# A change to a kernel

A Trainium2 kernel in raw Bass. Each change is traced through the code before it is run; then its result is given, and at the end why.

## The inputs

From the reference program:

~~~python
kernel_name = 'mk_seq_postln_d1_jaxref_r8_fe7d10'
~~~

The reference program's inputs, by name, type and shape:

~~~text
L0_attn_x: float32 [2, 1024, 128]
L0_attn_W_in: float32 [128, 512]
L0_attn_conv_w: float32 [256, 1, 4]
L0_attn_conv_b: float32 [256]
L0_attn_W_x: float32 [256, 32]
L0_attn_W_dt: float32 [256, 256]
L0_attn_b_dt: float32 [256]
L0_attn_A_log: float32 [16]
L0_attn_D: float32 [256]
L0_attn_W_out: float32 [256, 128]
L0_ffn_w_g: float32 [128, 8]
L0_ffn_c_fc: float32 [8, 128, 512]
L0_ffn_c_proj: float32 [8, 512, 128]
~~~

## The kernel

This version passes the check below. Parts that the changes do not touch are left out, as marked.

~~~python
from contextlib import ExitStack
import numpy as np
import concourse.bass as bass
from concourse import mybir
from concourse.alu_op_type import AluOpType as ALU
F32 = mybir.dt.float32
BF16 = mybir.dt.bfloat16
U32 = mybir.dt.uint32
ACT = mybir.ActivationFunctionType
AX = mybir.AxisListType
P = 128
BATCH, SEQ, D_MODEL = 2, 1024, 128
D_INNER, D_STATE, D_CONV = 256, 16, 4
TOKENS = BATCH * SEQ
DT = D_INNER // P
CH = 512
NCH = SEQ // CH
NQ = TOKENS // CH
TILES = TOKENS // P
TPC = CH // P
PAD = D_CONV - 1
N_EXP, TOP_K, D_HID = 8, 2, 512
# ... lines 23 to 35 left out
HALF = CAPACITY // 2
ROW_SETS = 4
RUNS = TOP_K * TILES
EPS = 1e-05
GROUPS = NQ
WIDE = D_MODEL + N_EXP
LAST = NQ * D_STATE - 1
# ... lines 43 to 48 stand in the diff
    def up(self, k=1):
        self.n += k
        return self.n
def layer_program(nc, x, W_in, channel_values, conv_rows, W_x, W_dt, A_log, W_out, w_g, c_fc, c_proj, out):
    with ExitStack() as ctx:
        def sb(name, shape, dt=F32):
            return ctx.enter_context(nc.sbuf_tensor(name, shape, dt))
        def sem(name):
            return ctx.enter_context(nc.semaphore(name))
# ... lines 58 to 60 left out
        w_in_sb = sb("w_in_sb", [P, 2 * D_INNER])
# ... lines 62 to 64 left out
        conv_w_sb = channel_sb[:, :, 0:D_CONV]
        conv_b_sb, b_dt_sb, d_sb = (channel_sb[:, :, D_CONV + k] for k in range(3))
        a_log_sb = sb("a_log_sb", [P, D_STATE])
        a_exp = sb("a_exp", [P, D_STATE])
        a_neg = sb("a_neg", [P, D_STATE])
        w_x_sb = sb("w_x_sb", [P, DT, 2 * D_STATE])
        w_x4 = sb("w_x4", [P, DT, 4, 2 * D_STATE])
        w_dt_sb = sb("w_dt_sb", [P, DT, D_INNER])
        w_out_sb = sb("w_out_sb", [P, DT, D_MODEL])
        w_out_t = sb("w_out_t", [P, DT, P])
        w_cat = sb("w_cat", [P, DT, WIDE])
        center = sb("center", [P, WIDE])
        w_g_sb = sb("w_g_sb", [P, N_EXP])
        ident = sb("ident", [P, P])
        diag_d = sb("diag_d", [P, DT, P])
        pick = sb("pick", [P, 2 * D_STATE], BF16)
        selector = sb("selector", [P, D_STATE, P], BF16)
# ... lines 82 to 85 left out
        KEEP_AT, OFFSET_AT = N_EXP, N_EXP + TOP_K * N_EXP * (1 + TPC)
        route_values = sb("route_values", [P, OFFSET_AT + TOP_K * TPC])
        def route_parts(values):
            return (values[:, 0:N_EXP], values[:, KEEP_AT:OFFSET_AT],
                    values[:, OFFSET_AT:OFFSET_AT + TOP_K * TPC].rearrange("p (k j) -> p k j", k=TOP_K))
        blank = sb("blank", [P, SLOTS // P // CLEARS, ROW])
# ... lines 92 to 98 stand in the diff
        u = sb("u", [P, DT, TOKENS])
        dt = sb("dt", [P, 2, DT, CH])
        dtu = sb("dtu", [P, 2, DT, CH])
        bc_sb = sb("bc_sb", [P, CH])
        bc_parts = sb("bc_parts", [P, TOKENS], BF16)
# ... lines 104 to 106 left out
        soft = sb("soft", [P, DT, CH])
        drive = sb("drive", [P, 2, DT, CH])
        state = sb("state", [P, RING, DT, CH])
# ... lines 110 to 157 left out
        psum = ctx.enter_context(nc.psum_tensor("psum", [P, 8, CH], F32))
        Y_BANK, B_BANK, A_BANK = 0, 2, 4
        W_BANKS = [6, 7, B_BANK]
# ... lines 161 to 165 left out
        RANKS_AT, RANKS = 2 * WIDE, (TOP_K + 1) * N_EXP * TPC
# ... lines 167 to 172 left out
        def x_of(q, k=PAD):
            b, c = divmod(q, NCH)
            return x_chan[:, b, c * CH + k:(c + 1) * CH + k]
# ... lines 176 to 181 stand in the diff
        conv_rows_loaded = sem("conv_rows_loaded")
        w_conv_made = sem("w_conv_made")
        w_mid_loaded = sem("w_mid_loaded")
# ... lines 185 to 200 stand in the diff
        soft_ready = sem("soft_ready")
# ... lines 202 to 204 left out
        w_taken = [sem(f"w_taken{i}") for i in range(3)]
        first_bc_taken = sem("first_bc_taken")
        bc_split = sem("bc_split")
        pick_made = sem("pick_made")
        w_x4_ready = sem("w_x4_ready")
        selector_ready = sem("selector_ready")
# ... lines 211 to 226 stand in the diff
        last_product_ready = sem("last_product_ready")
# ... lines 228 to 272 left out
        block = ctx.enter_context(nc.Block())
# ... lines 274 to 298 stand in the diff
                 {n: [n - 2] for n in range(4, D_STATE)} | LATE, {n: [n - 2] for n in range(9, D_STATE)} | LATER][q] for q in range(NQ)]
        @block.sync
        def _(sp):
# ... lines 302 to 308 stand in the diff
            blank_results = result_rows.rearrange("(g p r) d -> g p (r d)", g=CLEARS, p=P)
            def clear(g):
                sp.dma_start(blank_slots[g], blank[:, :, :].rearrange("p r d -> p (r d)")).then_inc(rows_cleared, 16)
                sp.dma_start(blank_results[g], zeros[:, :]).then_inc(rows_cleared, 16)
# ... lines 313 to 379 left out
        def _(pe):
            pe.wait_ge(ident_made, 2)
            def turn_x(q):
                pe.wait_ge(x_loaded[q], 16)
                if q >= 2:
                    pe.wait_ge(x_chan_ready[q - 2], 1)
# ... lines 386 to 397 stand in the diff
                b, c = divmod(q, NCH)
                for j in range(2):
                    t = PAD + c * CH + (2 * half + j) * P
                    last = nc.tensor.matmul(psum[:, bank, j * D_INNER:(j + 1) * D_INNER], x_chan[:, b, t:t + P], w_in_sb[:, D_INNER:],
                                            start=True, stop=True)
                return last
            def project_bc(q, bank):
                pe.wait_ge(u_ready, DT * (q + 1))
                for k in range(DT):
                    last = nc.tensor.matmul(psum[:, bank, :], w_x4[:, k, :, :].rearrange("p a b -> p (a b)"),
                                            u[:, k, q * CH:(q + 1) * CH], start=(k == 0), stop=(k == DT - 1))
                return last
            def project_dt(q, r, bank):
                for k in range(DT):
# ... lines 412 to 444 stand in the diff
                        nc.tensor.matmul(psum[:, Y_BANK + d, :], diag_d[:, d, :], u[:, d, q * CH:(q + 1) * CH],
# ... lines 446 to 475 left out
            def add_last():
                i = LAST % PRODUCTS
                for d in (1, 0):
# ... lines 479 to 482 left out
                    nc.tensor.matmul(psum[:, Y_BANK + d, :], ident[:, :], product[:, i, d, :],
                                     start=False, stop=True, skip_group_check=True).then_inc(summed, 1)
            def job_bank(name):
# ... lines 486 to 491 stand in the diff
                project_bc(q, bank).then_inc(made, 1)
            def dt_job(q, r):
                bank, made = job_bank(f"dt{q}{'ab'[r]}")
                project_dt(q, r, bank).then_inc(made, 1)
            def conv_job(q, d, taps):
                bank, made = job_bank(f"conv{q}{'ab'[d]}")
                for k in taps:
                    last = nc.tensor.matmul(psum[:, bank, :], w_conv[:, k, d * P:(d + 1) * P], x_of(q, k),
                                            start=(k == 0), stop=(k == D_CONV - 1))
                if D_CONV - 1 in taps:
                    last.then_inc(made, 1)
# ... lines 503 to 518 stand in the diff
                for j in range(2 * pair, 2 * pair + 2):
                    for k in range(DT):
                        nc.tensor.matmul(out_tile(q, j), y_chan[:, k, j * P:(j + 1) * P], w_cat[:, k, :], start=(k == 0), stop=False)
                    t = PAD + c * CH + j * P
                    last = nc.tensor.matmul(out_tile(q, j), x_chan[:, b, t:t + P], center[:, :], start=False, stop=True)
# ... lines 524 to 541 left out
            def count_choices(q):
                bank, made = job_bank(f"rank{q}")
                pe.wait_ge(chosen_ready, q + 1)
                at = ranks_psum(q)
# ... lines 546 to 548 left out
                nc.tensor.matmul(at[:, 1], minus_ones[:, :], marks_sum[:, 1, :, 0:TPC], start=False, stop=True)
                nc.tensor.matmul(at[:, 2], upto[:, :], marks[:, 1, :, 1:], start=True, stop=False)
# ... lines 551 to 602 stand in the diff
                        conv_job(3, 0, range(2 * (n - 9), 2 * (n - 8)))
                    if n == RANK[q]:
# ... lines 605 to 610 stand in the diff
# ... lines 611 to 674 left out
# ... lines 675 to 680 stand in the diff
            act.dma_start(w_dt_sb[:, :, :], W_dt.rearrange("(t p) m -> p t m", p=P)).then_inc(w_mid_loaded, 16)
# ... lines 682 to 721 stand in the diff
                return nc.scalar.activation(dt[:, q % 2, d, :], rows, ACT.Relu, bias=b_dt_sb[:, d:d + 1])
            act.wait_ge(act_step, step.up())
# ... lines 724 to 744 stand in the diff
                q, n = divmod(U, D_STATE)
                if q % NCH == 0:
                    act.wait_ge(scanned, DT * (U + 1))
                    nc.scalar.activation(carry[:, n, :], state[:, U % RING, :, CH - 1], ACT.Copy).then_inc(carried, 1)
            def job_made(name):
                bank, before = JOB[name]
                act.wait_ge(w_made[bank], before + 1)
                return psum[:, W_BANKS[bank], :], w_taken[bank]
# ... lines 753 to 759 left out
            def take_dt_job(q, d):
                rows, taken = job_made(f"dt{q}{'ab'[d]}")
                if d == 0:
# ... lines 763 to 769 stand in the diff
                act.wait_ge(act_step, step.n)
                nc.scalar.activation(soft[:, :, :], soft[:, :, :], ACT.Exp, scale=-1.0).then_inc(act_step, 1)
# ... lines 772 to 775 left out
            def take_conv(q, d):
                rows, taken = job_made(f"conv{q}{'ab'[d]}")
                nc.scalar.activation(u[:, d, q * CH:(q + 1) * CH], rows, ACT.Identity, bias=conv_b_sb[:, d:d + 1]).then_inc(taken, 1)
            def take_z(q, half):
                rows, taken = job_made(f"z{q}{'ab'[half]}")
                to = z_last[:, half, :] if q == NQ - 1 else z_tok[:, TPC * q + 2 * half:TPC * q + 2 * half + 2, :].rearrange("p j m -> p (j m)")
                nc.scalar.activation(to, rows, ACT.Copy).then_inc(taken, 1)
# ... lines 783 to 785 left out
            def silu_u(q):
                for d in "ab":
                    job_taken(f"conv{q}{d}")
                part = u[:, :, q * CH:(q + 1) * CH]
                nc.scalar.activation(part, part, ACT.Silu).then_inc(u_ready, DT)
            def silu_z(q):
                for half in "ab":
# ... lines 793 to 802 stand in the diff
                tiles = slice(TPC * q + 2 * pair, TPC * q + 2 * pair + 2)
                nc.scalar.activation(x1[:, tiles, :], rows[:, 0:2 * WIDE].rearrange("p (j m) -> p j m", m=WIDE)[:, :, 0:D_MODEL],
                                     ACT.Copy).then_inc(taken, 1)
# ... lines 806 to 830 left out
            def copy_sent(q):
                act.wait_ge(x1_ready, TPC * (q + 1))
                tiles = slice(TPC * q, TPC * (q + 1))
                nc.scalar.activation(sent[:, 1, tiles, 0:D_MODEL], sent[:, 0, tiles, 0:D_MODEL], ACT.Copy).then_inc(sent_copied, 1)
# ... lines 835 to 875 stand in the diff
                        carry_marks(q)
                    if n == SORT[q]:
# ... lines 878 to 884 left out
                    if n == EXPS[q]:
                        exponents(q - 1)
# ... lines 887 to 897 stand in the diff
# ... lines 898 to 932 left out
        def _(gp):
# ... lines 934 to 938 left out
            nc.gpsimd.memset(pick[:, :], 0.0).then_inc(gp_step, 1)
            for base in (0, 64, 96):
# ... lines 941 to 946 stand in the diff
            for d in range(DT):
# ... lines 948 to 954 stand in the diff
            gp.wait_ge(gp_step, step.up())
# ... lines 956 to 1006 left out
            def chain(ins):
                ins.then_inc(gp_step, 1)
                gp.wait_ge(gp_step, step.up())
# ... lines 1010 to 1049 left out
                                      oob_is_err=False).then_inc(seconds_sent if k else firsts_sent, 16)
# ... lines 1051 to 1067 stand in the diff
                        score(q - 1)
                    if n == ADD[q]:
# ... lines 1070 to 1072 left out
                    if q == 1 and n == PLACE[q]:
                        gp.wait_ge(rows_cleared, 16 * 2 * CLEARS)
# ... lines 1075 to 1082 stand in the diff
                for i in range(2):
# ... lines 1084 to 1093 left out
            for g in range(GROUPS):
                tiles = slice(TPC * g, TPC * (g + 1))
                gp.wait_ge(results_loaded[0][g], 16)
                nc.gpsimd.tensor_tensor(final[:, tiles, :], x1[:, tiles, :], results[:, tiles, :], ALU.add).then_inc(first_added, 1)
# ... lines 1098 to 1104 stand in the diff
                dve.wait_ge(dve_step, step.up())
# ... lines 1106 to 1137 stand in the diff
                    dve.wait_ge(dtu_ready, DT * (q + 1))
                dve.wait_ge(b_spread, U + 1)
                if U >= 2:
                    dve.wait_ge(scanned, DT * (U - 1))
                nc.vector.tensor_tensor(drive[:, U % 2, :, :], dtu[:, q % 2, :, :],
# ... lines 1143 to 1149 stand in the diff
                    reused = U - RING
                    if (reused // D_STATE) % NCH == 0:
                        dve.wait_ge(carried, reused // (NCH * D_STATE) * D_STATE + reused % D_STATE + 1)
                before = 0.0
# ... lines 1154 to 1160 stand in the diff
                dve.wait_ge(summed, DT * D_STATE * (q + 1))
                part = z_tok[:, TPC * q:TPC * (q + 1), :].rearrange("p j m -> p (j m)")
                nc.vector.tensor_tensor(part, part, psum[:, Y_BANK:Y_BANK + 2, :].rearrange("p a b -> p (a b)"), ALU.mult).then_inc(gated, 2)
# ... lines 1164 to 1266 left out
            def place_weights(q):
                bank, _ = JOB[f"rank{q}"]
                tiles = slice(TPC * q, TPC * (q + 1))
# ... lines 1270 to 1277 stand in the diff
            drives(0)
            for U in range(LAST + 1):
# ... lines 1280 to 1402 left out
~~~

## The check

Each version is built for the chip and then run in the instruction-level simulator with its race detector on. The run must end, and the outputs must be finite and agree with the reference within bounds. A version can fail by a data race, a semaphore race, a deadlock, NaN or inf, wrong values, a read of memory that it has not written, or a refusal by the build. The simulator fills memory that was never written with NaN and refuses most reads of bytes that still belong to an earlier tile.

## Change 1, to the kernel above

~~~diff
--- before.py
+++ after.py
@@ -43,6 +43,10 @@
 RING = 3
 PRODUCTS = 4
 C_SLOTS, C_PAIR = 4, 2
+PAUSES = (30, 60)
+FAR = tuple(U + 2 for U in PAUSES)
+def near(U):
+    return U - sum(m < U for m in FAR)
 class Tally:
     def __init__(self):
         self.n = 0
@@ -92,7 +96,6 @@
         zeros = sb("zeros", [P, RESULTS // P // CLEARS * D_MODEL])
         x_tok = sb("x_tok", [P, TILES, D_MODEL])
         x_chan = sb("x_chan", [P, BATCH, PAD + SEQ])
-        x_in = sb("x_in", [P, DT, PAD + NCH * CH])
         z_tok = sb("z_tok", [P, TILES - TPC, D_INNER])
         z_last = sb("z_last", [P, DT, CH])
         y_chan = sb("y_chan", [P, DT, CH])
@@ -176,6 +179,7 @@
         ident_made = sem("ident_made")
         consts_made = sem("consts_made")
         pads_made = sem("pads_made")
+        w_in_x_loaded = sem("w_in_x_loaded")
         x_loaded = [sem(f"x_loaded{q}") for q in range(NQ)]
         w_in_loaded = sem("w_in_loaded")
         vectors_loaded = sem("vectors_loaded")
@@ -185,16 +189,16 @@
         w_late_loaded = sem("w_late_loaded")
         x_turned = sem("x_turned")
         x_chan_ready = [sem(f"x_chan_ready{q}") for q in range(NQ)]
-        in_projected = [sem(f"in_projected{q}") for q in range(NCH)]
-        z_projected = [sem(f"z_projected{q}") for q in range(NCH)]
-        x_in_ready = sem("x_in_ready")
+        in_projected = sem("in_projected")
+        z_projected = sem("z_projected")
         z_ready = sem("z_ready")
         conv_done = sem("conv_done")
         u_ready = sem("u_ready")
         bc_projected = sem("bc_projected")
         dt_projected = sem("dt_projected")
         bc_rows_ready = sem("bc_rows_ready")
-        first_parts_ready = sem("first_parts_ready")
+        first_abs = sem("first_abs")
+        first_relu = sem("first_relu")
         c_stored = sem("c_stored")
         c_loaded = [sem(f"c_loaded{i}") for i in range(C_SLOTS)]
         bc_taken = sem("bc_taken")
@@ -211,16 +215,14 @@
         a_ready = sem("a_ready")
         diag_ready = sem("diag_ready")
         center_made = sem("center_made")
-        w_out_turned = sem("w_out_turned")
         w_out_t_ready = sem("w_out_t_ready")
-        w_cat_made = sem("w_cat_made")
-        w_cat_ready = sem("w_cat_ready")
         dve_step = sem("dve_step")
         act_step = sem("act_step")
         gp_step = sem("gp_step")
         b_spread = sem("b_spread")
         drive_ready = sem("drive_ready")
         decay_ready = sem("decay_ready")
+        far_decay_ready = sem("far_decay_ready")
         scanned = sem("scanned")
         carried = sem("carried")
         product_ready = sem("product_ready")
@@ -274,25 +276,27 @@
         x_rows = x.rearrange("b (j p) d -> p (b j) d", p=P)
         out_rows = out.rearrange("b (j p) d -> p (b j) d", p=P)
         LAST_BANKS = [[0, 1, 6, 7, 2], [3, 4, 5, 0, 1]]
-        JOBS = [("bc1", 0), ("dt1a", 1), ("dt1b", 0), ("conv2a", 1), ("conv2b", 0), ("z2a", 1), ("z2b", 0), ("z3a", 1), ("z3b", 0),
+        JOBS = [("conv1a", 0), ("conv1b", 1), ("z1a", 0), ("z1b", 1), ("bc1", 0), ("dt1a", 1), ("dt1b", 0), ("conv2a", 1), ("conv2b", 0),
+                ("z2a", 1), ("z2b", 0), ("wout", 1), ("wcat", 0),
                 ("bc2", 1), ("dt2a", 0), ("dt2b", 1), ("y0a", 0), ("y0b", 1), ("out0a", 0), ("out0b", 1), ("conv3a", 0), ("rank0", 1),
                 ("conv3b", 0),
                 ("bc3", 1), ("dt3a", 0), ("dt3b", 1), ("y1a", 0), ("y1b", 1), ("out1a", 0), ("out1b", 1), ("rank1", 1),
-                ("y2a", 0), ("y2b", 1), ("out2a", 0), ("out2b", 1), ("rank2", 1),
+                ("y2a", 0), ("y2b", 1), ("out2a", 0), ("out2b", 1), ("z3a", 0), ("rank2", 1), ("z3b", 0),
                 ("out3a", 0), ("out3b", 1), ("rank3", 2)]
+        BEHIND_FAR = {"bc3": FAR[0], "dt3a": FAR[0], "out3a": FAR[1], "out3b": FAR[1]}
         JOB = {name: (bank, sum(b == bank for _, b in JOBS[:k])) for k, (name, bank) in enumerate(JOBS)}
         GATE = [0, 2, 2, 2]
-        TURN = [0, 4, 4, 3]
-        OUT = [0, 6, 6, 5]
-        SORT = [0, 8, 8, 7]
-        MARK = [0, 9, 9, 8]
-        SQUARE = [0, 9, 9, 8]
-        RANK = [0, 10, 10, 9]
-        SCORE = [0, 10, 10, 9]
-        EXPS = [0, 11, 11, 10]
-        ADD = [0, 11, 11, 10]
-        SHARE = [0, 12, 12, 11]
-        PLACE = [0, 13, 13, 12]
+        TURN = [None, (4, 4), (4, 5), (3, 3)]
+        OUT = [0, 6, 7, 5]
+        SORT = [0, 8, 9, 7]
+        MARK = [0, 9, 10, 8]
+        SQUARE = [0, 9, 10, 8]
+        RANK = [0, 10, 11, 9]
+        SCORE = [0, 10, 11, 9]
+        EXPS = [0, 11, 12, 10]
+        ADD = [0, 11, 12, 10]
+        SHARE = [0, 12, 13, 11]
+        PLACE = [0, 13, 14, 12]
         LATE = {3: [0, 1]}
         LATER = {3: [], 4: [0], 5: [1], 6: [2], 7: [3, 4], 8: [5, 6]}
         SUMS = [[{n: [n - 2] for n in range(2, D_STATE)}, {n: [n - 2] for n in range(4, D_STATE)} | LATE,
@@ -302,7 +306,7 @@
             for q in range(NQ):
                 sp.dma_start(x_tok[:, TPC * q:TPC * (q + 1), :], x_rows[:, TPC * q:TPC * (q + 1), :]).then_inc(x_loaded[q], 16)
                 if q == 0:
-                    sp.dma_start(w_in_sb[:, :], W_in).then_inc(w_in_loaded, 16)
+                    sp.dma_start(w_in_sb[:, D_INNER:], W_in[:, D_INNER:]).then_inc(w_in_loaded, 16)
             sp.dma_start(w_out_sb[:, :, :], W_out.rearrange("(t p) m -> p t m", p=P)).then_inc(w_late_loaded, 16)
             sp.dma_start(w_g_sb[:, :], w_g).then_inc(w_late_loaded, 16)
             blank_slots = slot_rows.rearrange("(g p r) d -> g p (r d)", g=CLEARS, p=P)
@@ -386,12 +390,11 @@
                 for j in range(TPC):
                     last = nc.tensor.transpose(psum[:, W_BANKS[q % 2], j * P:(j + 1) * P], x_tok[:, TPC * q + j, :], ident[:, :])
                 last.then_inc(x_turned, 1)
-            X_BANKS, Z_BANKS = [Y_BANK, A_BANK], [B_BANK, Y_BANK]
-            def project_x(q):
-                pe.wait_ge(x_chan_ready[q], 1)
+            Z_BANK, BC_BANK = B_BANK, B_BANK + 1
+            def project_x():
+                pe.wait_ge(x_chan_ready[0], 1)
                 for d in range(DT):
-                    nc.tensor.matmul(psum[:, X_BANKS[q] + d, :], w_in_sb[:, d * P:(d + 1) * P], x_of(q),
-                                     start=True, stop=True).then_inc(in_projected[q], 1)
+                    nc.tensor.matmul(psum[:, Y_BANK + d, :], w_in_sb[:, d * P:(d + 1) * P], x_of(0), start=True, stop=True).then_inc(in_projected, 1)
             def project_z(q, half, bank):
                 if q == NQ - 1:
                     return nc.tensor.matmul(psum[:, bank, :], w_in_sb[:, (DT + half) * P:(DT + half + 1) * P], x_of(q), start=True, stop=True)
@@ -412,33 +415,33 @@
                     last = nc.tensor.matmul(psum[:, bank, :], w_dt_sb[:, k, r * P:(r + 1) * P],
                                             u[:, k, q * CH:(q + 1) * CH], start=(k == 0), stop=(k == DT - 1))
                 return last
-            for _ in range(10):
-                nc.tensor.transpose(psum[:, Y_BANK, 0:P], ident[:, :], ident[:, :])
+            for _ in range(5):
+                nc.tensor.matmul(psum[:, Y_BANK, 0:P], ident[:, :], ident[:, :], start=True, stop=True)
             turn_x(0)
+            pe.wait_ge(w_in_x_loaded, 16)
+            project_x()
             pe.wait_ge(w_in_loaded, 16)
-            project_x(0)
+            for half in range(2):
+                project_z(0, half, Z_BANK + half).then_inc(z_projected, 1)
             turn_x(1)
-            for d in range(DT):
-                project_z(0, d, Z_BANKS[0] + d).then_inc(z_projected[0], 1)
-            project_x(1)
-            turn_x(2)
-            pe.wait_ge(x_in_ready, DT)
-            for d in range(DT):
-                project_z(1, d, Z_BANKS[1] + d).then_inc(z_projected[1], 1)
+            pe.wait_ge(w_x4_ready, 1)
+            for k in range(DT):
+                pe.wait_ge(u_ready, k + 1)
+                if k == 0:
+                    pe.wait_ge(z_ready, DT)
+                part = u[:, k, 0:CH]
+                for r in range(DT):
+                    last = nc.tensor.matmul(psum[:, A_BANK + r, :], w_dt_sb[:, k, r * P:(r + 1) * P], part, start=(k == 0), stop=(k == DT - 1))
+                    if k:
+                        last.then_inc(dt_projected, 1)
+                    if r == 0:
+                        last = nc.tensor.matmul(psum[:, BC_BANK, :], w_x4[:, k, :, :].rearrange("p a b -> p (a b)"), part,
+                                                start=(k == 0), stop=(k == DT - 1))
+                        if k:
+                            last.then_inc(bc_projected, 1)
+                if k == 0:
+                    turn_x(2)
             turn_x(3)
-            pe.wait_ge(w_x4_ready, 1)
-            pe.wait_ge(x_chan_ready[2], 1)
-            project_bc(0, W_BANKS[0]).then_inc(bc_projected, 1)
-            pe.wait_ge(x_in_ready, DT * NCH)
-            for r in range(DT):
-                project_dt(0, r, A_BANK + r).then_inc(dt_projected, 1)
-            pe.wait_ge(w_late_loaded, 32)
-            pe.wait_ge(center_made, 1)
-            pe.wait_ge(x_chan_ready[NQ - 1], 1)
-            for k in range(DT):
-                nc.tensor.transpose(psum[:, W_BANKS[1], k * P:(k + 1) * P], w_out_sb[:, k, :], ident[:, :])
-            nc.tensor.matmul(psum[:, W_BANKS[1], DT * P:DT * P + N_EXP], center[:, 0:D_MODEL], w_g_sb[:, :],
-                             start=True, stop=True).then_inc(w_out_turned, 1)
             def start_y(q):
                 for d in range(DT):
                     if q == NQ - 1:
@@ -486,6 +489,8 @@
                 bank, before = JOB[name]
                 if before:
                     pe.wait_ge(w_taken[bank], before)
+                if name in BEHIND_FAR:
+                    pe.wait_ge(scanned, DT * (BEHIND_FAR[name] + 1))
                 return W_BANKS[bank], w_made[bank]
             def bc_job(q):
                 bank, made = job_bank(f"bc{q}")
@@ -503,16 +508,31 @@
             def z_job(q, half):
                 bank, made = job_bank(f"z{q}{'ab'[half]}")
                 project_z(q, half, bank).then_inc(made, 1)
-            def turn_y(q):
+            def turn_w_out():
+                bank, made = job_bank("wout")
+                pe.wait_ge(w_late_loaded, 32)
+                pe.wait_ge(center_made, 1)
+                for k in range(DT):
+                    nc.tensor.transpose(psum[:, bank, k * P:(k + 1) * P], w_out_sb[:, k, :], ident[:, :])
+                nc.tensor.matmul(psum[:, bank, DT * P:DT * P + N_EXP], center[:, 0:D_MODEL], w_g_sb[:, :], start=True, stop=True).then_inc(made, 1)
+            def center_w_out():
+                bank, made = job_bank("wcat")
+                pe.wait_ge(w_out_t_ready, 1)
+                for k in range(DT):
+                    last = nc.tensor.matmul(psum[:, bank, k * WIDE:(k + 1) * WIDE], w_out_t[:, k, :], center[:, :], start=True, stop=True)
+                last.then_inc(made, 1)
+            def turn_y(q, d):
                 pe.wait_ge(gated, 2 * (q + 1))
-                for d in range(DT):
-                    bank, made = job_bank(f"y{q}{'ab'[d]}")
-                    for j in range(TPC):
-                        last = nc.tensor.transpose(psum[:, bank, j * P:(j + 1) * P], z_tok[:, TPC * q + j, d * P:(d + 1) * P], ident[:, :])
-                    last.then_inc(made, 1)
+                bank, made = job_bank(f"y{q}{'ab'[d]}")
+                for j in range(TPC):
+                    last = nc.tensor.transpose(psum[:, bank, j * P:(j + 1) * P], z_tok[:, TPC * q + j, d * P:(d + 1) * P], ident[:, :])
+                last.then_inc(made, 1)
             def project_out(q, pair):
                 for d in "ab":
                     turned, before = JOB[f"y{q}{d}"]
+                    pe.wait_ge(w_taken[turned], before + 1)
+                if q == 0:
+                    turned, before = JOB["wcat"]
                     pe.wait_ge(w_taken[turned], before + 1)
                 bank, made = job_bank(f"out{q}{'ab'[pair]}")
                 b, c = divmod(q, NCH)
@@ -551,52 +571,55 @@
                 nc.tensor.matmul(at[:, 2], ones[:, :], marks_sum[:, 1, :, 0:TPC], start=False, stop=False)
                 nc.tensor.matmul(at[:, 2], ones[:, :], marks_sum[:, 0, :, TPC:TPC + 1].to_broadcast([P, N_EXP, TPC]),
                                  start=False, stop=True).then_inc(made, 1)
-            pe.wait_ge(w_out_t_ready, 2)
-            for k in range(DT):
-                last = nc.tensor.matmul(psum[:, W_BANKS[1], k * WIDE:(k + 1) * WIDE], w_out_t[:, k, :], center[:, :], start=True, stop=True)
-            last.then_inc(w_cat_made, 1)
+            pe.wait_ge(x_chan_ready[2], 1)
+            pe.wait_ge(w_conv_made, 1)
+            conv_job(1, 0, range(D_CONV))
             pe.wait_ge(selector_ready, 1)
             pe.wait_ge(first_bc_taken, 1)
-            pe.wait_ge(z_ready, DT * NCH)
             spread_b(0)
             spread_b(1)
             pe.wait_ge(diag_ready, DT)
             start_y(0)
-            pe.wait_ge(w_cat_ready, 1)
+            pe.wait_ge(x_chan_ready[3], 1)
             for U in range(LAST + 1):
                 q, n = divmod(U, D_STATE)
                 if 2 <= U + 1 <= LAST:
                     spread_b(U + 1)
                 if q and n < 2:
                     add_to_y(U - 2)
-                if q == NQ - 1 and n == TURN[q]:
-                    turn_y(q - 1)
+                if q == NQ - 1 and n == TURN[q][0]:
+                    for d in range(DT):
+                        turn_y(q - 1, d)
                 if q and n == 3:
                     pe.wait_ge(gated, 2 * q)
                     start_y(q)
                 for k in SUMS[q].get(n, []):
                     add_to_y(q * D_STATE + k)
                 if q == 0:
-                    if n == 0:
+                    if n <= 1:
+                        conv_job(1, 1, range(2 * n, 2 * n + 2))
+                    elif n <= 3:
+                        z_job(1, n - 2)
+                    elif n == 4:
                         bc_job(1)
-                    elif n <= 2:
-                        dt_job(1, n - 1)
                     elif n <= 6:
-                        pe.wait_ge(w_conv_made, 1)
-                        conv_job(2, 0, [n - 3])
+                        dt_job(1, n - 5)
                     elif n <= 10:
-                        conv_job(2, 1, [n - 7])
+                        conv_job(2, (n - 7) // 2, range((n - 7) % 2 * 2, (n - 7) % 2 * 2 + 2))
                     elif n <= 12:
                         z_job(2, n - 11)
-                    elif n <= 14:
-                        z_job(3, n - 13)
+                    elif n == 13:
+                        turn_w_out()
+                    elif n == 15:
+                        center_w_out()
                 else:
-                    if n == 0 and q < NQ - 1:
+                    if n == q - 1 and q < NQ - 1:
                         bc_job(q + 1)
-                    elif n in (1, 2) and q < NQ - 1:
-                        dt_job(q + 1, n - 1)
-                    if n == TURN[q] and q < NQ - 1:
-                        turn_y(q - 1)
+                    elif n in (q, q + 1) and q < NQ - 1:
+                        dt_job(q + 1, n - q)
+                    for d in range(DT):
+                        if n == TURN[q][d] and q < NQ - 1:
+                            turn_y(q - 1, d)
                     if n in (OUT[q], OUT[q] + 1):
                         project_out(q - 1, n - OUT[q])
                     if q == 1 and n in (9, 10):
@@ -605,6 +628,8 @@
                         count_choices(q - 1)
                     if q == 1 and n in (12, 13):
                         conv_job(3, 1, range(2 * (n - 12), 2 * (n - 11)))
+                    if q == NQ - 1 and n in (9, 11):
+                        z_job(3, (n - 9) // 2)
             project_last_x()
             add_to_y(LAST - 1)
             add_last()
@@ -675,6 +700,7 @@
         @block.scalar
         def _(act):
             step = Tally()
+            act.dma_start(w_in_sb[:, 0:D_INNER], W_in[:, 0:D_INNER]).then_inc(w_in_x_loaded, 16)
             act.dma_start(channel_sb[:, :, :], channel_values).then_inc(vectors_loaded, 16)
             act.dma_start(a_log_sb[:, :], A_log.partition_broadcast(P)).then_inc(vectors_loaded, 16)
             act.dma_start(w_x_sb[:, :, :], W_x.rearrange("(t p) m -> p t m", p=P)).then_inc(w_mid_loaded, 16)
@@ -682,40 +708,23 @@
             act.dma_start(conv_rows_sb[:, :, :].rearrange("p k d -> p (k d)"),
                           conv_rows.rearrange("k d -> (k d)").partition_broadcast(P)).then_inc(conv_rows_loaded, 16)
             act.preload_act_table(ACT.Silu)
-            act.wait_ge(pick_made, 1)
-            nc.scalar.activation(selector[:, :, :], pick[:, 0:D_STATE].unsqueeze(2).to_broadcast([P, D_STATE, P]),
-                                 ACT.Copy).then_inc(selector_ready, 1)
-            def copy_x_in(q):
-                for d in range(DT):
-                    act.wait_ge(in_projected[q], d + 1)
-                    nc.scalar.activation(x_in[:, d, PAD + q * CH:PAD + (q + 1) * CH], psum[:, [Y_BANK, A_BANK][q] + d, :],
-                                         ACT.Copy).then_inc(x_in_ready, 1)
-            def activate_z(q):
-                act.wait_ge(z_projected[q], DT)
-                bank = [B_BANK, Y_BANK][q]
-                nc.scalar.activation(z_tok[:, TPC * q:TPC * (q + 1), :].rearrange("p j m -> p (j m)"),
-                                     psum[:, bank:bank + DT, :].rearrange("p a b -> p (a b)"), ACT.Silu).then_inc(z_ready, DT)
-            def activate_u(q):
-                for d in range(DT):
-                    act.wait_ge(conv_done, DT * q + d + 1)
-                    part = u[:, d, q * CH:(q + 1) * CH]
-                    nc.scalar.activation(part, part, ACT.Silu).then_inc(u_ready, 1)
+            def activate_z():
+                act.wait_ge(z_projected, DT)
+                nc.scalar.activation(z_tok[:, 0:TPC, :].rearrange("p j m -> p (j m)"),
+                                     psum[:, B_BANK:B_BANK + DT, :].rearrange("p a b -> p (a b)"), ACT.Silu).then_inc(z_ready, DT)
+            def activate_u(d):
+                act.wait_ge(conv_done, d + 1)
+                nc.scalar.activation(u[:, d, 0:CH], u[:, d, 0:CH], ACT.Silu).then_inc(u_ready, 1)
             def copy_x(q):
                 act.wait_ge(x_turned, q + 1)
                 nc.scalar.activation(x_of(q), psum[:, W_BANKS[q % 2], :], ACT.Copy).then_inc(x_chan_ready[q], 1)
-            copy_x_in(0)
-            activate_z(0)
-            copy_x_in(1)
+            activate_z()
+            activate_u(0)
+            copy_x(1)
             copy_x(2)
-            activate_z(1)
-            copy_x(3)
-            act.wait_ge(vectors_loaded, 16 * 2)
-            activate_u(0)
-            act.wait_ge(bc_projected, 1)
-            nc.scalar.activation(bc_sb[:, :], psum[:, W_BANKS[0], :], ACT.Copy).then_inc(bc_rows_ready, 1)
-            nc.scalar.activation(bc_parts[:, 0:CH], psum[:, W_BANKS[0], :], ACT.Copy).then_inc(first_parts_ready, 1)
             activate_u(1)
             act.preload_act_table_set("natural_log_exp_and_others")
+            act.wait_ge(vectors_loaded, 16 * 2)
             nc.scalar.activation(a_exp[:, :], a_log_sb[:, :], ACT.Exp).then_inc(act_step, 1)
             def take_dt(q, d, rows):
                 nc.scalar.activation(soft[:, d, :], rows, ACT.Abs, bias=b_dt_sb[:, d:d + 1]).then_inc(act_step, 1)
@@ -724,21 +733,29 @@
             nc.scalar.mul(a_neg[:, :], a_exp[:, :], -1.0).then_inc(a_ready, 1)
             for d in range(DT):
                 act.wait_ge(dt_projected, d + 1)
-                take_dt(0, d, psum[:, A_BANK + d, :]).then_inc(act_step, 1)
-                act.wait_ge(act_step, step.up(2) - 1)
+                nc.scalar.activation(soft[:, d, :], psum[:, A_BANK + d, :], ACT.Abs, bias=b_dt_sb[:, d:d + 1]).then_inc(first_abs, 1)
+                act.wait_ge(first_abs, d + 1)
                 nc.scalar.activation(soft[:, d, :], soft[:, d, :], ACT.Exp, scale=-1.0).then_inc(act_step, 1)
                 act.wait_ge(act_step, step.up())
                 nc.scalar.activation(soft[:, d, :], soft[:, d, :], ACT.Ln, bias=1.0).then_inc(soft_ready, 1)
-            act.wait_ge(w_out_turned, 1)
-            nc.scalar.activation(w_out_t[:, :, :].rearrange("p k m -> p (k m)"), psum[:, W_BANKS[1], 0:DT * P], ACT.Copy).then_inc(w_out_t_ready, 1)
-            nc.scalar.activation(center[:, D_MODEL:WIDE], psum[:, W_BANKS[1], DT * P:DT * P + N_EXP], ACT.Copy).then_inc(w_out_t_ready, 1)
             def decays(U):
                 q, n = divmod(U, D_STATE)
                 for d in range(DT):
-                    if n == 0:
+                    if n <= 1:
                         act.wait_ge(dt_ready, DT * q + d + 1)
+                    if U == 0:
+                        act.wait_ge(first_relu, d + 1)
+                    if U in FAR:
+                        if d == 0:
+                            for i in range(2):
+                                name = [name for name, first in BEHIND_FAR.items() if first == U and JOB[name][0] == i][0]
+                                act.wait_ge(w_taken[i], JOB[name][1])
+                        nc.scalar.activation(psum[:, W_BANKS[d], :], dt[:, q % 2, d, :], ACT.Exp,
+                                             scale=a_neg[:, n:n + 1]).then_inc(far_decay_ready, 1)
+                        continue
                     if U:
-                        act.wait_ge(scanned, DT * (U - 1) + d + 1)
+                        before = U - 2 if U - 1 in FAR else U - 1
+                        act.wait_ge(scanned, DT * before + d + 1)
                     nc.scalar.activation(psum[:, A_BANK + d, :], dt[:, q % 2, d, :], ACT.Exp,
                                          scale=a_neg[:, n:n + 1]).then_inc(decay_ready, 1)
             def keep_last(U):
@@ -763,7 +780,8 @@
                     act.wait_ge(dt_ready, DT * q)
                     act.wait_ge(dtu_ready, DT * q)
                     if q >= 2:
-                        act.wait_ge(decay_ready, DT * D_STATE * (q - 1))
+                        act.wait_ge(decay_ready, DT * near(D_STATE * (q - 1)))
+                        act.wait_ge(far_decay_ready, DT * (D_STATE * (q - 1) - near(D_STATE * (q - 1))))
                 take_dt(q, d, rows).then_inc(taken, 1)
                 step.up()
             def soften_exp(q):
@@ -793,10 +811,9 @@
                     job_taken(f"z{q}{half}")
                 part = z_last[:, :, :] if q == NQ - 1 else z_tok[:, TPC * q:TPC * (q + 1), :]
                 nc.scalar.activation(part, part, ACT.Silu).then_inc(z_ready, DT)
-            def copy_y(q):
-                for d in range(DT):
-                    rows, taken = job_made(f"y{q}{'ab'[d]}")
-                    nc.scalar.activation(y_chan[:, d, :], rows, ACT.Copy).then_inc(taken, 1)
+            def copy_y(q, d):
+                rows, taken = job_made(f"y{q}{'ab'[d]}")
+                nc.scalar.activation(y_chan[:, d, :], rows, ACT.Copy).then_inc(taken, 1)
             def take_out(q, pair):
                 act.wait_ge(logits_copied, 2 * q + pair + 1)
                 rows, taken = job_made(f"out{q}{'ab'[pair]}")
@@ -835,41 +852,69 @@
             def carry_marks(q):
                 act.wait_ge(ranks_taken, q)
                 nc.scalar.activation(marks[:, 0:TOP_K, :, 0], marks_sum[:, :, :, TPC], ACT.Copy).then_inc(marks_carried, 1)
+            def take_w_out():
+                rows, taken = job_made("wout")
+                nc.scalar.activation(w_out_t[:, :, :].rearrange("p k m -> p (k m)"), rows[:, 0:DT * P], ACT.Copy).then_inc(w_out_t_ready, 1)
+                nc.scalar.activation(center[:, D_MODEL:WIDE], rows[:, DT * P:DT * P + N_EXP], ACT.Copy).then_inc(taken, 1)
+            def take_w_cat():
+                rows, taken = job_made("wcat")
+                nc.scalar.activation(w_cat[:, :, :].rearrange("p k m -> p (k m)"), rows[:, 0:DT * WIDE], ACT.Copy).then_inc(taken, 1)
             act.wait_ge(a_ready, 1)
             decays(0)
-            act.wait_ge(w_cat_made, 1)
-            nc.scalar.activation(w_cat[:, :, :].rearrange("p k m -> p (k m)"), psum[:, W_BANKS[1], 0:DT * WIDE], ACT.Copy).then_inc(w_cat_ready, 1)
             for U in range(LAST + 1):
                 q, n = divmod(U, D_STATE)
-                if U < LAST:
+                if U in PAUSES:
+                    if q == 1:
+                        take_conv(3, 1)
+                    else:
+                        take_z(3, 1)
+                    decays(U + 2)
+                if U < LAST and U + 1 not in FAR:
                     decays(U + 1)
                 keep_last(U)
+                if U in PAUSES:
+                    act.preload_act_table(ACT.Silu)
+                    if q == 1:
+                        silu_u(3)
+                    else:
+                        silu_z(3)
+                    act.preload_act_table_set("natural_log_exp_and_others")
                 if q < NQ - 1:
-                    if n == 1:
+                    first = 5 if q == 0 else q
+                    if n == first:
                         take_bc(q + 1)
-                    elif n in (2, 3):
-                        take_dt_job(q + 1, n - 2)
-                    elif n == 4:
+                    elif n in (first + 1, first + 2):
+                        take_dt_job(q + 1, n - first - 1)
+                    elif n == first + 3:
                         soften_exp(q + 1)
-                    elif n == (5 if q == 0 else 6):
+                    elif n == (first + 4 if q == 0 else first + 5):
                         soften_log(q + 1)
                 if q == 0:
-                    if n in (7, 11):
-                        take_conv(2, (n - 7) // 4)
+                    if n == 0:
+                        take_conv(1, 0)
+                    elif n == 2:
+                        take_conv(1, 1)
+                        act.preload_act_table(ACT.Silu)
+                        silu_u(1)
+                        act.preload_act_table_set("natural_log_exp_and_others")
+                    elif n in (3, 4):
+                        take_z(1, n - 3)
+                    elif n in (9, 11):
+                        take_conv(2, (n - 9) // 2)
                     elif n in (12, 13):
                         take_z(2, n - 12)
                     elif n == 14:
-                        take_z(3, 0)
+                        take_w_out()
                     elif n == 15:
-                        take_z(3, 1)
                         act.preload_act_table(ACT.Silu)
                         silu_u(2)
+                        silu_z(1)
                         silu_z(2)
-                        silu_z(3)
                         act.preload_act_table_set("natural_log_exp_and_others")
                 else:
-                    if n == TURN[q] + 1:
-                        copy_y(q - 1)
+                    for d in range(DT):
+                        if n == TURN[q][d] + 1:
+                            copy_y(q - 1, d)
                     if q >= 2 and n == 1:
                         carry_marks(q - 1)
                     if q == NQ - 1 and n == EXPS[q] + 2:
@@ -887,11 +932,10 @@
                         normalize_first(q - 1)
                     if n == EXPS[q] + 1:
                         copy_sent(q - 1)
-                    if q == 1 and n == 14:
-                        take_conv(3, 1)
-                        act.preload_act_table(ACT.Silu)
-                        silu_u(3)
-                        act.preload_act_table_set("natural_log_exp_and_others")
+                    if q == 1 and n == 0:
+                        take_w_cat()
+                    if q == NQ - 1 and n == 10:
+                        take_z(3, 0)
             square(NQ - 1)
             guess_root(NQ - 1)
             exponents(NQ - 1)
@@ -941,6 +985,8 @@
                 gp.wait_ge(gp_step, step.up())
                 nc.gpsimd.affine_select(out=pick[:, :], in_=pick[:, :], compare_op=ALU.not_equal, fill=1.0, base=-base,
                                         pattern=[[-1, 2 * D_STATE]], channel_multiplier=1).then_inc(pick_made if base == 96 else gp_step, 1)
+            gp.wait_ge(pick_made, 1)
+            nc.gpsimd.tensor_copy(selector[:, :, :], pick[:, 0:D_STATE].unsqueeze(2).to_broadcast([P, D_STATE, P])).then_inc(selector_ready, 1)
             gp.wait_ge(w_mid_loaded, 32)
             nc.gpsimd.tensor_copy(w_x4[:, :, :, :], w_x_sb[:, :, :].unsqueeze(2).to_broadcast([P, DT, 4, 2 * D_STATE])).then_inc(w_x4_ready, 1)
             gp.wait_ge(vectors_loaded, 16 * 2)
@@ -948,7 +994,7 @@
                 nc.gpsimd.tensor_tensor(diag_d[:, d, :], ident[:, :], d_sb[:, d:d + 1].to_broadcast([P, P]), ALU.mult).then_inc(diag_ready, 1)
             nc.gpsimd.tensor_scalar(center[:, 0:D_MODEL], ident[:, :], 1.0, -1.0 / D_MODEL, ALU.mult, ALU.add).then_inc(center_made, 1)
             gp.wait_ge(conv_rows_loaded, 16)
-            gp.wait_ge(w_in_loaded, 16)
+            gp.wait_ge(w_in_x_loaded, 16)
             nc.gpsimd.tensor_tensor(w_conv[:, :, :], conv_rows_sb[:, :, :],
                                     w_in_sb[:, 0:D_INNER].unsqueeze(1).to_broadcast([P, D_CONV, D_INNER]), ALU.mult).then_inc(w_conv_made, 1)
             nc.gpsimd.memset(blank[:, :, :], 0.0).then_inc(gp_step, 1)
@@ -1051,17 +1097,17 @@
             def scatter_some(q, first, count):
                 for i in range(first, first + count):
                     scatter(i // TPC, TPC * q + i % TPC)
-            EARLY = D_STATE - PLACE[1]
+            EARLY = [D_STATE - n for n in PLACE]
             U_PLACE = (NQ - 1) * D_STATE + PLACE[NQ - 1]
             for U in range(LAST + 1):
                 q, n = divmod(U, D_STATE)
                 multiply(U)
                 if q < NQ - 1:
-                    if n == 2:
+                    if n == (6 if q == 0 else q + 1):
                         split_bc(q + 1)
-                    elif n == 7:
+                    elif n == (10 if q == 0 else 6 + q):
                         finish_dt(q + 1)
-                    elif n == 9:
+                    elif n == (11 if q == 0 else 8 + q):
                         times_u(q + 1)
                 if q:
                     if n == SCORE[q]:
@@ -1075,8 +1121,8 @@
                         gp.wait_ge(sent_tagged, 1)
                     if n >= PLACE[q] and U < LAST - 1:
                         scatter_some(q - 1, n - PLACE[q], 1)
-                    if q >= 2 and n < RUNS // NQ - EARLY:
-                        scatter_some(q - 2, n + EARLY, 1)
+                    if q >= 2 and n < RUNS // NQ - EARLY[q - 1]:
+                        scatter_some(q - 2, n + EARLY[q - 1], 1)
             scatter_some(NQ - 2, LAST - 1 - U_PLACE, RUNS // NQ - (LAST - 1 - U_PLACE))
             scatter_some(NQ - 1, 0, RUNS // NQ)
             for g in range(PAIRS):
@@ -1098,7 +1144,6 @@
         @block.vector
         def _(dve):
             step = Tally()
-            nc.vector.memset(x_in[:, :, 0:PAD], 0.0).then_inc(pads_made, 1)
             nc.vector.memset(x_chan[:, :, 0:PAD], 0.0).then_inc(pads_made, 1)
             def chain(ins):
                 ins.then_inc(dve_step, 1)
@@ -1106,32 +1151,33 @@
             def copy_x(q):
                 dve.wait_ge(x_turned, q + 1)
                 nc.vector.tensor_copy(x_of(q), psum[:, W_BANKS[q % 2], :]).then_inc(x_chan_ready[q], 1)
-            def convolve(q):
-                for d in range(DT):
-                    dve.wait_ge(x_in_ready, DT * q + d + 1)
-                    nc.vector.tensor_scalar(u[:, d, q * CH:(q + 1) * CH], x_in[:, d, q * CH:(q + 1) * CH],
-                                            conv_w_sb[:, d, 0:1], conv_b_sb[:, d:d + 1], ALU.mult, ALU.add).then_inc(dve_step, 1)
-                for k in range(1, D_CONV):
-                    first = step.up(DT) - DT
-                    for d in range(DT):
-                        dve.wait_ge(dve_step, first + d + 1)
-                        part = u[:, d, q * CH:(q + 1) * CH]
-                        nc.vector.scalar_tensor_tensor(part, x_in[:, d, q * CH + k:(q + 1) * CH + k], conv_w_sb[:, d, k:k + 1], part,
-                                                       ALU.mult, ALU.add).then_inc(conv_done if k == PAD else dve_step, 1)
+            def convolve(d):
+                dve.wait_ge(in_projected, d + 1)
+                rows = psum[:, Y_BANK + d, :]
+                chain(nc.vector.tensor_scalar(u[:, d, 0:CH], rows, conv_w_sb[:, d, PAD:PAD + 1], conv_b_sb[:, d:d + 1], ALU.mult, ALU.add))
+                for s in range(1, D_CONV):
+                    part = u[:, d, s:CH]
+                    last = nc.vector.scalar_tensor_tensor(part, rows[:, 0:CH - s], conv_w_sb[:, d, PAD - s:D_CONV - s], part, ALU.mult, ALU.add)
+                    if s < PAD:
+                        chain(last)
+                last.then_inc(conv_done, 1)
             def split_bc():
                 at = slice(0, CH)
-                dve.wait_ge(first_parts_ready, 1)
+                rows = psum[:, B_BANK + 1, :]
+                dve.wait_ge(bc_projected, 1)
+                nc.vector.tensor_copy(bc_sb[:, :], rows).then_inc(bc_rows_ready, 1)
+                chain(nc.vector.tensor_copy(bc_parts[:, at], rows))
                 dve.wait_ge(bc_rows_ready, 1)
                 chain(nc.vector.tensor_tensor(bc_rest[64:, :], bc_sb[64:, :], bc_parts[64:, at], ALU.subtract))
                 chain(nc.vector.tensor_copy(bc_parts[64:, at], bc_rest[64:, :]))
                 nc.vector.tensor_tensor(bc_parts[96:, at], bc_rest[96:, :], bc_parts[96:, at], ALU.subtract).then_inc(first_bc_taken, 1)
             copy_x(0)
-            copy_x(1)
             dve.wait_ge(vectors_loaded, 16 * 2)
-            dve.wait_ge(pads_made, 2)
+            dve.wait_ge(pads_made, 1)
             convolve(0)
             convolve(1)
             split_bc()
+            copy_x(3)
             def drives(U):
                 q, n = divmod(U, D_STATE)
                 if n == 0:
@@ -1143,7 +1189,12 @@
                                         psum[:, B_BANK + U % 2, :].unsqueeze(1).to_broadcast([P, DT, CH]), ALU.mult).then_inc(drive_ready, 1)
             def scan(U, d):
                 q, n = divmod(U, D_STATE)
-                dve.wait_ge(decay_ready, DT * U + d + 1)
+                if U in FAR:
+                    dve.wait_ge(far_decay_ready, DT * FAR.index(U) + d + 1)
+                    decay = psum[:, W_BANKS[d], :]
+                else:
+                    dve.wait_ge(decay_ready, DT * near(U) + d + 1)
+                    decay = psum[:, A_BANK + d, :]
                 dve.wait_ge(drive_ready, U + 1)
                 if U >= RING:
                     dve.wait_ge(product_ready, U - RING + 1)
@@ -1154,7 +1205,7 @@
                 if q % NCH:
                     dve.wait_ge(carried, q // NCH * D_STATE + n + 1)
                     before = carry[:, n, d:d + 1]
-                nc.vector.tensor_tensor_scan(state[:, U % RING, d, :], psum[:, A_BANK + d, :], drive[:, U % 2, d, :], before,
+                nc.vector.tensor_tensor_scan(state[:, U % RING, d, :], decay, drive[:, U % 2, d, :], before,
                                              ALU.mult, ALU.add).then_inc(scanned, 1)
             def gate(q):
                 dve.wait_ge(z_ready, DT * (q + 1))
@@ -1270,8 +1321,11 @@
                 dve.wait_ge(weight_ready, q + 1)
                 nc.vector.tensor_tensor(sent[:, :, tiles, ROW_WEIGHT], weight[:, :, :], kept_of(q), ALU.mult).then_inc(w_taken[bank], 1)
             for d in range(DT):
+                dve.wait_ge(first_abs, d + 1)
+                nc.vector.tensor_scalar(dt[:, 0, d, :], psum[:, A_BANK + d, :], b_dt_sb[:, d:d + 1], 0.0, ALU.add, ALU.max).then_inc(first_relu, 1)
+            for d in range(DT):
                 dve.wait_ge(soft_ready, d + 1)
-                dve.wait_ge(act_step, 4 + 3 * d)
+                dve.wait_ge(first_relu, d + 1)
                 nc.vector.tensor_tensor(dt[:, 0, d, :], dt[:, 0, d, :], soft[:, d, :], ALU.add).then_inc(dt_ready, 1)
                 dve.wait_ge(dt_ready, d + 1)
                 nc.vector.tensor_tensor(dtu[:, 0, d, :], dt[:, 0, d, :], u[:, d, 0:CH], ALU.mult).then_inc(dtu_ready, 1)
~~~

### Trace

1. The diff, in order.
   - Constants: `PAUSES = (30, 60)`, `FAR = (32, 62)`, `near`. `x_in` goes; `w_in_x_loaded`, `first_abs`, `first_relu`, `far_decay_ready` come; `w_out_turned`, `w_cat_made`, `w_cat_ready`, `x_in_ready`, `first_parts_ready` go.
   - `JOBS` gains conv1, z1, wout, wcat on banks 6 and 7; `BEHIND_FAR` and the schedule lists change.
   - Sync and ACT load the two halves of `w_in_sb` separately.
   - PE: new prologue, `turn_w_out`, `center_w_out`, split `turn_y`, new loop positions.
   - ACT: new prologue, far decays, `take_w_out`, `take_w_cat`, pauses.
   - Gpsimd: makes `selector`; shifted schedule; `EARLY` per chunk.
   - DVE: convolves from PSUM, makes the first bc parts and the first relu, scans far decays.

2. Split load. PE waits `w_in_x_loaded` 16 before `project_x`, and `w_in_loaded` 16 before `project_z`, which reads `w_in_sb[:, D_INNER:]`. Gpsimd reads only `0:D_INNER` for `w_conv` and waits `w_in_x_loaded`. Each half has its own semaphore at 16. This closes.

3. DVE convolution. `rows` is bank 0 or 1, after `in_projected` d+1. Tap s uses `conv_w_sb[:, d, PAD - s:D_CONV - s]`: s=0 takes tap 3, s=3 takes tap 0, with source columns 0..CH-s-1, the causal shift with zero padding. The first op and s=1, 2 go through `chain`; s=3 increments `conv_done`. `start_y(0)` overwrites banks 0 and 1 only after PE waited `u_ready` 2, which follows `conv_done` 2. Closed.

4. Banks 2 and 3. `project_z` fills them and `activate_z` reads them. PE waits `z_ready` 2 before writing `BC_BANK` = 3. DVE reads bank 3 after `bc_projected`; `spread_b(0)` follows `first_bc_taken`. `bc_sb` is next written by `take_bc(1)`, behind a PE job issued after that same wait. Closed.

5. Prologue order. PE at k=0 needs `u_ready` 1 and `z_ready` 2, then issues `turn_x(2)`, which needs `x_chan_ready[0]`. ACT runs `activate_z`, `activate_u(0)`, `copy_x(1)`, `copy_x(2)`, `activate_u(1)`, so k=1 can start. `turn_x(3)` needs `x_chan_ready[1]`, from ACT. DVE `copy_x(3)` comes after `split_bc`, whose bank 3 is complete by then. No circle.

6. Banks 4 and 5. Could ACT Abs and DVE relu read one bank at once? DVE waits `first_abs` d+1, incremented by the Abs itself, and `decays(0)` waits `first_relu` d+1 before overwriting. The Trainium skill's PSUM page makes even two engines' reads of one bank a collision; both are ordered here.

7. Far decays. At U=30 ACT takes conv3b, then `decays(32)` waits `w_taken[0]` for all before dt3a and `w_taken[1]` for all before bc3, the last of these conv3b and rank0. PE's bc3 at U=33 waits `scanned` 66, which means scan 32 is done. For U=33, `before` is 31 and `near(33)` is 32, so the scan waits `decay_ready` 65 and 66; issued counts are 64 for U=0..31, then 65, 66. For U=63, `near` is 61, giving 123 and 124. At U=60 z3b is taken just before `decays(62)`, and out3a/out3b wait for scan 62. Where DVE places rank0 and rank2 is on unprinted lines; `PLACE` gives U=29 and U=60, whose decays precede the pauses.

8. dt reuse. `take_dt_job` for q=3 waits `decay_ready` 2*near(32) = 64 and a far count of 0. Those are the decays of U=16..31, the readers of `dt[:, 1]`; far U=32 reads `dt[:, 0]`. Closed.

9. Job order in chunk 0. PE: conv1b at n=0,1; z1 at 2,3; bc1 at 4; dt1 at 5,6; conv2 at 7..10; z2 at 11,12; wout at 13; wcat at 15. ACT takes them at n=0,2,3,4,5,6,7,9,11,12,13,14, and wcat at U=16. The bank sequence agrees with `JOBS`. The first conv1a waits `x_chan_ready[2]` for bank 6, and conv1b follows the wait on `x_chan_ready[3]` for bank 7.

10. wout and wcat. `turn_w_out` uses bank 7. ACT takes it in two instructions: the copy to `w_out_t` does `.then_inc(w_out_t_ready, 1)`; the copy to `center[:, D_MODEL:WIDE]` does `.then_inc(taken, 1)`, and `taken` is `w_taken[1]`. The removed code counted both on `w_out_t_ready` and PE waited for 2.
    `center_w_out` now waits `pe.wait_ge(w_out_t_ready, 1)` and multiplies by `center[:, :]`, all 136 columns. Which wait covers columns 128..135?

11. `job_bank("wcat")` waits on `w_taken[0]`, since wcat has bank 0. Earlier jobs of bank 0 are conv1a, z1a, bc1, dt1b, conv2b, z2b, so the value is 6, reached by ACT's z2b copy at n=13, before the wout copies. The wait that would cover the center write is `w_taken[1]` at wout's count plus one; `center_w_out` has none. It first appears in `job_bank` for bc2 at U=16, after wcat was issued.

12. Could PE inherit the order from another wait at U=14 or 15? `spread_b` and `add_to_y` are served by DVE and gpsimd with drives and products of older steps; product 13 needs scan 13, whose decays ACT issued at U=12. ACT puts the wout copies in after `decays(15)`, so nothing PE needs by U=15 follows the second copy. ACT being a FIFO does not help: the first copy's increment fires on that copy's completion, while the second copy is still to run. So PE may read `center[:, 128:136]` during or before ACT's write.

13. Remaining places. The gpsimd `selector` copy follows `pick_made` 1, and PE waits `selector_ready`. `project_out(0)` waits for wcat's taken count. `silu_z(1)` precedes `silu_z(2)`, so `z_ready` counts stay in order. `EARLY[q - 1]` at q=2 is 3 and at q=3 is 2, matching scatters 0..2 at n=13..15 and 0..1 at n=14,15.

14. Weighing: no deadlock or refusal follows from the printed lines. The one fault is the unordered pair on `center[:, 128:136]`, ACT write against PE read; it lacks an ordering edge on every schedule, so the race detector should report it at U=15. Stale or unwritten gate columns would be only its consequence. The forecast is a data race.

Verdict before the run: it fails with a data race (chance of passing: 6 in 100).

### Result

The version failed with a data race.

~~~text
RaceCondition: Single-core race (core 0)
READ(center) without proper synchronization with prior op WRITE(center) which is Activation instruction #85, but this READ is only synchronized with Activation instructions through #84.
Prior Instruction I-1736 : ACT Activation out=[dt.float32@center_set+128:[[136, 128], [1, 8]]] in=[dt.float32@psum_set+3840:[[4096, 128], [1, 8]], 0, 1, 0] func=ActivationFunctionType.Copy  update:S[w_taken1]++1
Current Instruction I-524 :  PE Matmult wait:S[w_out_t_ready]>=1 out=[dt.float32@psum_set+3072:[[4096, 128], [1, 136]]] in=[dt.float32@center_set:[[136, 128], [1, 136]], dt.float32@w_out_t_set:[[256, 128], [1, 128]]] start_tensor_calc=True stop_tensor_calc=True tile_size=(128, 128) tile_position=(0, 0) 
~~~

## Trying a fix

Steps 10 to 12 found this. I-1736, Activation #85, is the copy into `center[:, D_MODEL:WIDE]` with `w_taken1`; I-524 is the matmul of `center_w_out`, ordered only through #84 by `w_out_t_ready`. It must also wait for the count of `wout` on `w_taken`.

~~~diff
--- before.py
+++ after.py
@@ -519,4 +519,6 @@
                 bank, made = job_bank("wcat")
                 pe.wait_ge(w_out_t_ready, 1)
+                turned, before = JOB["wout"]
+                pe.wait_ge(w_taken[turned], before + 1)
                 for k in range(DT):
                     last = nc.tensor.matmul(psum[:, bank, k * WIDE:(k + 1) * WIDE], w_out_t[:, k, :], center[:, :], start=True, stop=True)
~~~

The added wait counts the center copy itself, so both operands of the matmul are complete. ACT issues that copy directly after the one already awaited, so no new circle arises. The next increment of `w_taken[1]` belongs to bc2, which PE issues after this wait, so the count is safe. `project_out` reads `center` later still. The remaining risk is a fault in the later schedule, far decays or unprinted lines, that the race at U=15 hid. Chance of passing: 77 in 100.

The patched version passed the check.

The pass confirms that the added wait supplies the missing order and that no later fault of this input was hidden; the version was not run on a chip. It cures the race and gives up only the unsafe overlap of the matmul with the center copy. "It must also wait for the count of `wout`" is too strong: the copy to `center` could be issued first, with `w_out_t_ready` still incremented by the copy to `w_out_t` after it. That order was not run.

## Why change 1 failed

The deciding rule is that a wait covers only the instruction that makes the awaited increment and what is ordered before it: the last write by another engine to every column that a read takes must be covered by the read's own wait or by an order that reaches it through earlier waits. The message states it for this pair. Before the change, both copies counted on `w_out_t_ready` and PE waited for 2. The Trainium skill's architecture page calls unsynced access to the same memory a real hazard, so a chip could give wrong gate columns in `w_cat`, depending on timing (not run).

The trace in hindsight. The forecast was right. Steps 10 to 12 decided it: they found a wait on the first copy alone and searched for any other wait that could cover the second. The recount agrees: 6 earlier jobs in bank 0 before wcat, 5 in bank 1 before wout. The failing run settles the question of step 12, whether PE inherits the order from `spread_b` or `add_to_y`: it does not. The pass of the patched version settles, for the simulator only, the far-decay and bank-order doubts of steps 5 to 9; the ranks' place in step 7 rested partly on left-out DVE lines.

To carry over. When a change moves an increment to another semaphore or lowers an awaited count, check that each consumer is still ordered, by its own wait, through earlier ones or, on the writing engine itself, by an explicit drain, after the last write to everything it reads, a slice of a larger tensor included.
